# Spreading the index-structure checks over the layer-0 projection loop, and preparing all scaled bias rows for layer 1 ahead of use

A Trainium2 kernel in raw Bass, reviewed for correctness before it was run.

## The reference

~~~python
import numpy as np
import jax
import jax.numpy as jnp
def _softmax(x, axis=-1):
    return jax.nn.softmax(x, axis=axis)
def _gelu(x):
    return jax.nn.gelu(x, approximate=True)
def _silu(x):
    return jax.nn.silu(x)
def _sigmoid(x):
    return jax.nn.sigmoid(x)
def _layernorm(x, axis=-1, eps=1e-05):
    m = jnp.mean(x, axis=axis, keepdims=True)
    v = jnp.var(x, axis=axis, keepdims=True)
    return (x - m) / jnp.sqrt(v + eps)
def _scatter_add(tgt, idx, src, axis=0):
    return tgt.at[idx].add(src)
def _segment_sum(src, seg, n):
    return jax.ops.segment_sum(src, seg, n)
kernel_name = 'mk_gnn_preln_d2_gnn_r32_1cfdfe'
def setup_inputs(seed: int=0):
    np.random.seed(seed)
    _w = jnp.asarray
    def _rec_inputs():
        import jax
        import jax.numpy as jnp
        _gk = jax.random.key(seed)
        x = -0.000202 + 1 * jax.random.normal(jax.random.fold_in(_gk, 1), (3125, 128), jnp.float32)
        _s = jax.random.randint(jax.random.fold_in(_gk, 2), (25000,), 0, 3125, jnp.int32)
        _d = jax.random.randint(jax.random.fold_in(_gk, 3), (25000,), 0, 3125, jnp.int32)
        _loop = jnp.arange(3125, dtype=jnp.int32)
        src = jnp.concatenate([_s, _d, _loop])
        dst = jnp.concatenate([_d, _s, _loop])
        _o = jnp.argsort(dst, stable=True)
        src = src[_o]
        dst = dst[_o]
        edge_attr_32 = 0.000196303 + 1.00016 * jax.random.normal(jax.random.fold_in(_gk, 11), (53125, 32), jnp.float32)
        return (x, src, dst, edge_attr_32)
    x, src, dst, edge_attr_32 = _rec_inputs()
    def _L0_gnn_setup():
        import jax, jax.numpy as jnp
        import numpy as np
        N_NODES = 50000
        N_EDGES = 25000
        IN_F = 128
        OUT_F = 128
        HEADS = 8
        HEAD_DIM = OUT_F // HEADS
        EDGE_F = 32
        key = jax.random.key(seed)
        ks = jax.random.split(key, 14)
        s = lambda fan_in: 1.0 / np.sqrt(fan_in)
        return {'node_features': jax.random.normal(ks[0], (N_NODES, IN_F), jnp.float32), 'edge_index': jax.random.randint(ks[1], (2, N_EDGES), 0, N_NODES, jnp.int64), 'edge_features': jax.random.normal(ks[2], (N_EDGES, EDGE_F), jnp.float32), 'Wq': jax.random.uniform(ks[3], (IN_F, OUT_F), jnp.float32, -s(IN_F), s(IN_F)), 'bq': jnp.zeros((OUT_F,), jnp.float32), 'Wk': jax.random.uniform(ks[4], (IN_F, OUT_F), jnp.float32, -s(IN_F), s(IN_F)), 'bk': jnp.zeros((OUT_F,), jnp.float32), 'Wv': jax.random.uniform(ks[5], (IN_F, OUT_F), jnp.float32, -s(IN_F), s(IN_F)), 'bv': jnp.zeros((OUT_F,), jnp.float32), 'We': jax.random.uniform(ks[6], (EDGE_F, HEADS), jnp.float32, -s(EDGE_F), s(EDGE_F)), 'be': jnp.zeros((HEADS,), jnp.float32), 'Wo': jax.random.uniform(ks[7], (OUT_F, OUT_F), jnp.float32, -s(OUT_F), s(OUT_F)), 'bo': jnp.zeros((OUT_F,), jnp.float32)}
    _L0_gnn_all = _L0_gnn_setup()
    _L0_gnn_in = {k: v for k, v in _L0_gnn_all.items() if k in ('Wq', 'bq', 'Wk', 'bk', 'Wv', 'bv', 'We', 'be', 'Wo', 'bo')}
    del _L0_gnn_all
    def _L1_gnn_setup():
        import jax, jax.numpy as jnp
        import numpy as np
        EPS = 1e-15
        MAX_TANH_ARG = 1.0 - 1e-05
        def logmap0(x):
            norm = jnp.linalg.norm(x, axis=-1, keepdims=True)
            norm_c = jnp.clip(norm, EPS, MAX_TANH_ARG)
            scale = jnp.arctanh(norm_c) / jnp.maximum(norm, EPS)
            return scale * x
        def expmap0(v):
            norm = jnp.linalg.norm(v, axis=-1, keepdims=True)
            scale = jnp.tanh(norm) / jnp.maximum(norm, EPS)
            return scale * v
        key = jax.random.key(seed)
        k1, k2, k3, k4 = jax.random.split(key, 4)
        N, E, D_IN, D_OUT = (50000, 18750, 128, 128)
        x = jax.random.uniform(k1, (N, D_IN), dtype=jnp.float32)
        edge_index = jax.random.randint(k2, (2, E), 0, N, dtype=jnp.int32)
        W = jax.random.normal(k3, (D_OUT, D_IN), dtype=jnp.float32) / np.sqrt(D_IN)
        b = jax.random.normal(k4, (D_OUT,), dtype=jnp.float32) * 0.01
        return {'x': x, 'edge_index': edge_index, 'W': W, 'b': b}
    _L1_gnn_all = _L1_gnn_setup()
    _L1_gnn_in = {k: v for k, v in _L1_gnn_all.items() if k in ('W', 'b')}
    del _L1_gnn_all
    return {'x': x, 'src': src, 'dst': dst, 'edge_attr_32': edge_attr_32, 'L0_gnn_Wq': _L0_gnn_in['Wq'], 'L0_gnn_bq': _L0_gnn_in['bq'], 'L0_gnn_Wk': _L0_gnn_in['Wk'], 'L0_gnn_bk': _L0_gnn_in['bk'], 'L0_gnn_Wv': _L0_gnn_in['Wv'], 'L0_gnn_bv': _L0_gnn_in['bv'], 'L0_gnn_We': _L0_gnn_in['We'], 'L0_gnn_be': _L0_gnn_in['be'], 'L0_gnn_Wo': _L0_gnn_in['Wo'], 'L0_gnn_bo': _L0_gnn_in['bo'], 'L1_gnn_W': _L1_gnn_in['W'], 'L1_gnn_b': _L1_gnn_in['b']}
def reference(x, src, dst, edge_attr_32, L0_gnn_Wq, L0_gnn_bq, L0_gnn_Wk, L0_gnn_bk, L0_gnn_Wv, L0_gnn_bv, L0_gnn_We, L0_gnn_be, L0_gnn_Wo, L0_gnn_bo, L1_gnn_W, L1_gnn_b):
    import jax
    import jax.numpy as jnp
    def _L0_gnn_ref(node_features, edge_index, edge_features, Wq, bq, Wk, bk, Wv, bv, We, be, Wo, bo):
        import jax, jax.numpy as jnp
        import numpy as np
        N_NODES = 50000
        N_EDGES = 25000
        IN_F = 128
        OUT_F = 128
        HEADS = 8
        HEAD_DIM = OUT_F // HEADS
        EDGE_F = 32
        n_nodes = node_features.shape[0]
        n_edges = edge_index.shape[1]
        sources, targets = (edge_index[0], edge_index[1])
        scale = HEAD_DIM ** (-0.5)
        Q = (node_features @ Wq + bq).reshape(n_nodes, HEADS, HEAD_DIM)
        K = (node_features @ Wk + bk).reshape(n_nodes, HEADS, HEAD_DIM)
        V = (node_features @ Wv + bv).reshape(n_nodes, HEADS, HEAD_DIM)
        Q_t = Q[targets]
        K_s = K[sources]
        V_s = V[sources]
        scores = jnp.sum(Q_t * K_s, axis=-1) * scale
        scores = scores + (edge_features @ We + be)
        max_s = jax.ops.segment_max(scores, targets, num_segments=n_nodes)
        scores = scores - max_s[targets]
        exp_s = jnp.exp(scores)
        denom = jax.ops.segment_sum(exp_s, targets, num_segments=n_nodes) + 1e-10
        probs = exp_s / denom[targets]
        weighted_V = probs[:, :, None] * V_s
        aggregated = jax.ops.segment_sum(weighted_V.reshape(n_edges, -1), targets, num_segments=n_nodes)
        return aggregated @ Wo + bo
    def _L1_gnn_ref(x, edge_index, W, b):
        import jax, jax.numpy as jnp
        import numpy as np
        EPS = 1e-15
        MAX_TANH_ARG = 1.0 - 1e-05
        def logmap0(x):
            norm = jnp.linalg.norm(x, axis=-1, keepdims=True)
            norm_c = jnp.clip(norm, EPS, MAX_TANH_ARG)
            scale = jnp.arctanh(norm_c) / jnp.maximum(norm, EPS)
            return scale * x
        def expmap0(v):
            norm = jnp.linalg.norm(v, axis=-1, keepdims=True)
            scale = jnp.tanh(norm) / jnp.maximum(norm, EPS)
            return scale * v
        num_nodes = x.shape[0]
        src, dst = (edge_index[0], edge_index[1])
        x_tangent = logmap0(x)
        h = x_tangent @ W.T + b
        ones = jnp.ones(src.shape[0], dtype=jnp.float32)
        deg = jax.ops.segment_sum(ones, dst, num_segments=num_nodes) + jax.ops.segment_sum(ones, src, num_segments=num_nodes)
        deg = jnp.maximum(deg, 1.0)
        dinv = deg ** (-0.5)
        msg = h[src] * (dinv[src] * dinv[dst])[:, None]
        out = jax.ops.segment_sum(msg, dst, num_segments=num_nodes)
        return expmap0(out)
    edge_index = jnp.stack([src, dst])
    h = jnp.maximum(_layernorm(x, axis=-1), 0.0)
    x = x + _L0_gnn_ref(h, edge_index, edge_attr_32, L0_gnn_Wq, L0_gnn_bq, L0_gnn_Wk, L0_gnn_bk, L0_gnn_Wv, L0_gnn_bv, L0_gnn_We, L0_gnn_be, L0_gnn_Wo, L0_gnn_bo)
    h = jnp.maximum(_layernorm(x, axis=-1), 0.0)
    x = x + _L1_gnn_ref(h, edge_index, L1_gnn_W, L1_gnn_b)
    return x
_drawn_inputs = setup_inputs
def setup_inputs(seed=0):
    import zlib
    import numpy as np
    out = dict(_drawn_inputs(seed))
    spreads = {'L0_gnn_bq': (0.0, 0.8),
     'L0_gnn_bk': (0.0, 2.0),
     'L0_gnn_bv': (0.0, 0.1),
     'L0_gnn_be': (0.0, 2.0),
     'L0_gnn_bo': (0.0, 0.1)}
    factors = {'L0_gnn_Wq': 7.679, 'L0_gnn_Wk': 7.372, 'L1_gnn_b': 22.938}
    for name, (base, spread) in spreads.items():
        noise = np.random.default_rng([zlib.crc32(name.encode()), seed]).standard_normal(out[name].shape)
        drawn = base * np.exp(spread * noise) if base else spread * noise
        out[name] = jnp.asarray(drawn.astype(out[name].dtype))
    for name, factor in factors.items():
        out[name] = (out[name] * factor).astype(out[name].dtype)
    return out
~~~

## The kernel before

This version passed the check below.

Parts that the change does not touch are left out, as marked.

~~~python
from contextlib import ExitStack
import numpy as np
import concourse.bass as bass
from concourse import mybir
F32 = mybir.dt.float32
BF16 = mybir.dt.bfloat16
F16 = mybir.dt.float16
I32 = mybir.dt.int32
ALU = mybir.AluOpType
ACT = mybir.ActivationFunctionType
AX_X = mybir.AxisListType.X
P = 128
N = 3125
NT = 25
NPAD = NT * P
E = 53125
T = 13
GE = P * T
GROUPS = -(-E // GE)
H = 8
DH = 16
D = 128
EF = 32
C = H * (DH + 1)
HT = H * T
BIG = -1.0e30
EPS_LN = 1e-5
ATANH_MAX = 1.0 - 1e-5
SERIES_BELOW = 0.125
HI, LO = 50, 64
PCH = 5
CH = [(0, 4), (4, 8), (8, 12), (12, 13)]
NCH = len(CH)
TA = CH[2][1]
class Steps:
    def __init__(self, nc, eng, sem, base):
        self.nc, self.eng, self.sem, self.base, self.k = nc, eng, sem, base, 0
    def mark(self, ins):
        self.k += 1
        ins.then_inc(self.sem, 1)
    def sync(self):
        self.eng.wait_ge(self.sem, self.base + self.k)
    def then(self, ins):
# ... lines 44 to 52 left out
NA = 11
NB = 5
N1 = 15
DG = GROUPS // 2
W = 32
ROW0 = [min(max(round((t + 0.5) * P * N / E - W / 2), 0), P - W) for t in range(T)]
BANKS = [(0, 4), (4, 8), (8, 12), (12, 16), (16, 20), (20, 24), (24, NT)]
HALVES = [(0, 4), (4, 7)]
ROUND = 12582912.0
SC = H + C + 1
TILES = GROUPS * T
NE = 14
NN = 2
# ... lines 66 to 80 left out
def build(nc, x, src_t, dst_t, dst_before, dst_after, dst_first, dst_run, src_run, attr, wqkv, bqkv, we, be, wo, bo, w1t, b1,
          ident_in, iota_in, imj_in, out):
    q_tab = nc.dram_tensor("q_tab", (NPAD, D), F32, kind="Internal").ap()
    kv_tab = nc.dram_tensor("kv_tab", (NPAD, 2 * D), F32, kind="Internal").ap()
    x2_tab = nc.dram_tensor("x2_tab", (NPAD, D + 1), F32, kind="Internal").ap()
    hs_tab = nc.dram_tensor("hs_tab", (NPAD, D), F32, kind="Internal").ap()
    dinv_tab = nc.dram_tensor("dinv_tab", (NPAD, 1), F32, kind="Internal").ap()
    od_tab = nc.dram_tensor("od_tab", (NPAD, 1), F32, kind="Internal").ap()
    state_tab = nc.dram_tensor("state_tab", (NPAD, SC), F32, kind="Internal").ap()
    sum_tab = nc.dram_tensor("sum_tab", (NPAD, D), F32, kind="Internal").ap()
    line_tab = nc.dram_tensor("line_tab", (2 * GROUPS, P), F32, kind="Internal").ap()
    with ExitStack() as ctx:
        def sb(name, shape, dt=F32):
            return ctx.enter_context(nc.sbuf_tensor(name, shape, dt))
        def pb(name, shape, dt=F32):
            return ctx.enter_context(nc.psum_tensor(name, shape, dt))
        def sem(name):
            return ctx.enter_context(nc.semaphore(name))
# ... lines 99 to 154 left out
        S = sb("S", [P, 2, T, P])
        ST = sb("ST", [P, 2, T, P])
# ... lines 157 to 172 left out
        R = sb("R", [P, 2, C + 1])
        fb = sb("fb", [P, H])
        rden = sb("rden", [P, H])
        agn = sb("agn", [P, D])
        agT = sb("agT", [P, D])
        x2 = sb("x2", [P, 2, D + 1])
        od_t = sb("od_t", [P, NT])
        v2 = sb("v2", [P, 2, NT])
        y2 = sb("y2", [P, 2, NT])
        t2 = sb("t2", [P, 2, NT])
        hsq = sb("hsq", [P, 2, D])
        hsr = sb("hsr", [P, D])
        ss_t = sb("ss_t", [P, NT])
        dinv_t = sb("dinv_t", [P, NT])
        sm = sb("sm", [P, 8, NT])
        rat = sb("rat", [P, NT])
        lnv = sb("lnv", [P, NT])
        b1d = sb("b1d", [P, 2, D])
        hs_t = qkv[:].rearrange("p a c d -> p (a c d)")[:, 0:NT * D].rearrange("p (n d) -> p n d", d=D)
        y_out = b1d
        ss = sb("ss", [P, 1])
        sm1 = sb("sm1", [P, 4])
        th = sb("th", [P, 1])
        nrm = sb("nrm", [P, 1])
        src_run_i = sb("src_run_i", [P, DG, T], I32)
        run_row = sb("run_row", [P, DG, T])
        def place(tile, at, n=DG * T):
            return tile[:, at * DG * T:at * DG * T + n]
        def runs(words):
            return words.rearrange("p (g t) -> p g t", g=DG)
        early = S[:, 1].rearrange("p t e -> p (t e)")
        dst_run_i = runs(place(early, 1)).bitcast(I32)
        row0 = runs(place(early, 2))
        late = bwd_reset8[:].rearrange("p g h t -> p (g h t)")
        src_hi = runs(place(late, 0))
        src_key = runs(place(late, 1))
        iota_key = place(late, 2, NT * W // 2).bitcast(F16)
        zeros_b = place(late, 4, 256)[0:1, :].bitcast(BF16)
        oh_keys = [ST[:].rearrange("p a t e -> p (a t e)").bitcast(BF16),
                   fwd_reset8[:].rearrange("p g h t -> p (g h t)").bitcast(BF16)]
        def oh_key(t):
            at = t % 7 * NT * W
            return oh_keys[t // 7][:, at:at + NT * W]
        oh_node = wv[:].rearrange("p t c -> p (t c)").bitcast(BF16)[:, 0:T * P].rearrange("p (t k) -> p t k", t=T)
        counts = xt[:, :, 0:D]
        checks = S[:, 0].rearrange("p t e -> p (t e)")[:, 0:2 * GROUPS * T + GROUPS + 2 + 2 * DG * T]
        faults = sb("faults", [P, 1])
        faults_row = sb("faults_row", [1, P])
        orderly_i = sb("orderly_i", [1, 1], I32)
        e_query = kv[:, 0, 0, 0:D]
        e_kv = kv[:, 0, 1, :]
        e_old = kv[:, 0, 2, 0:SC]
        e_new = kv[:, 0, 3, 0:SC]
        e_prod = kv[:, 0, 4, 0:D]
        same_dst, same_src, far_dst, dst_rep, src_rep = [ST[:, 0, i, :] for i in range(5)]
        sc_rep = S[:, 0, 0:H, :]
        sc_seen = S[:, 1, 0:H, :]
        e_wv = wv[:, 0, :]
        e_attr = attr_s[0:EF, 0, 3, :]
        e_idx = sb("e_idx", [P, 2], I32)
        e_ids = sb("e_ids", [P, 2])
# ... lines 234 to 367 left out
        turned = [ps_f, ps_c]
        def h1_of(i):
            bank = [ps_q[0], ps_q[1], ps_s[0], ps_s[1], ps_b, ps_r, turned[1]][i // 4]
            return bank[:, i % 4 * D:(i % 4 + 1) * D]
        def known(g):
            return isinstance(g, int)
        def orderly(eng, passed):
            wait_apart(eng, s_orderly, 1, passed)
            return eng.to_reg(eng.value_load(orderly_i[0:1, 0:1], min_val=0, max_val=1))
        @block.sync
        def _(sp):
# ... lines 379 to 404 left out
            sp.dma_start(line[:], line_tab.partition_broadcast(H)).then_inc(s_line, 16)
            sp.wait_ge(s_base, 1)
            sp.wait_ge(s_tab[0], 32 * 3)
            sp.wait_ge(s_tab[1], 32 * 2)
# ... lines 409 to 411 left out
            def load_edges(g, b):
                if not (known(g) and g < 2):
                    wait_apart(sp, s_bias, g - 1, (s_base, 1))
                sp.dma_start(attr_s[:, b, 0:3, :],
                             attr[bass.ds(g, 1), 0:3 * P, :].rearrange("o (k p) e -> p (o k) e", p=P)).then_inc(s_attr[b], 16)
# ... lines 417 to 419 left out
                if not (known(g) and g < 2):
                    wait_apart(sp, s_qt, NCH * (g - 1), (s_base, 1))
                sp.dma_start(qwin[:, b, :], q_tab[bass.ds(w, P), :]).then_inc(s_qwin[b], 16)
            def load_nodes(g, b):
                w = base_of(g)
                if not (known(g) and g < 2):
                    wait_apart(sp, s_x2, 2 * g - 2, (s_base, 1))
                sp.dma_start(xwin[:, b, 0:D], x[bass.ds(w, P), :]).then_inc(s_xwin[b], 16)
            def store_nodes(g, b):
                w = base_of(g)
                wait_apart(sp, s_x2, 2 * g + 2, (s_base, 1))
                if not (known(g) and g == 0):
                    wait_apart(sp, s_x2st, 16 * g, (s_base, 1))
                sp.dma_start(x2_tab[bass.ds(w, P), :], x2[:, b, :]).then_inc(s_x2st, 16)
            in_order = orderly(sp, (s_base, 1))
# ... lines 435 to 454 left out
            with sp.Else():
# ... lines 456 to 459 left out
                with sp.Fori(0, TILES) as k:
                    wait_apart(sp, s_e_idx, 2 * k + 2, (s_base, 1))
                    sp.dma_start(e_attr, attr.rearrange("g (t e) p -> (g t) e p", e=EF)[bass.ds(k, 1)]
                                 .rearrange("o e p -> e (o p)")).then_inc(s_e_attr, 16)
                sp.wait_ge(s_e_put[0], 16 * TILES)
                sp.wait_ge(s_e_put[1], 16 * TILES)
                with sp.Fori(0, NT) as n:
                    sp.dma_start(e_old, state_tab[bass.ds(n * P, P), :]).then_inc(s_n_got, 16)
                    sp.dma_start(e_kv[:, 0:D], x[bass.ds(n * P, P), :]).then_inc(s_n_got, 16)
                    wait_apart(sp, s_n_x2, 2 * n + 2, (s_base, 1))
                    sp.dma_start(x2_tab[bass.ds(n * P, P), :], x2[:, 0, :]).then_inc(s_n_put, 16)
                    wait_apart(sp, s_n_put, 16 * n + 16, (s_base, 1))
                sp.dma_start(od_t[:], od_tab.rearrange("(p n) o -> p (n o)", n=NT)).then_inc(s_odl, 16)
            for c in range(NT // PCH):
                rows = slice(PCH * c, PCH * c + PCH)
                sp.dma_start(xt[:, rows, :], node_rows(x2_tab)[:, rows, :]).then_inc(s_x2l[c], 16)
            sp.wait_ge(s_dinv, 1)
            sp.dma_start(dinv_tab.rearrange("(p n) o -> p (n o)", n=NT), dinv_t[:]).then_inc(s_dvst, 16)
            for c in range(NT // PCH):
                rows = slice(PCH * c, PCH * c + PCH)
                sp.wait_ge(s_hs, PCH * (c + 1))
                sp.dma_start(node_rows(hs_tab)[:, rows, :], hs_t[:, rows, :]).then_inc(s_hsst, 16)
            sp.wait_ge(s_dvst, 16)
            def load_window(g, b):
                w = base_of(g)
                if not (known(g) and g < 2):
                    wait_apart(sp, s_y1, g - 1, (s_base, 1))
                sp.dma_start(xwin[:, b, 0:D], x2_tab[bass.ds(w, P), 0:D]).then_inc(s_xw1[b], 16)
                sp.dma_start(xwin[:, b, D:D + 1], dinv_tab[bass.ds(w, P), :]).then_inc(s_xw1[b], 16)
            def store_out(g, b):
                w = base_of(g)
                wait_apart(sp, s_y1, g + 1, (s_base, 1))
                if not (known(g) and g == 0):
                    wait_apart(sp, s_yst, 16 * g, (s_base, 1))
                sp.dma_start(out[bass.ds(w, P), :], y_out[:, b, :]).then_inc(s_yst, 16)
            with sp.If_eq(in_order, 1):
                load_window(0, 0)
# ... lines 497 to 504 left out
            with sp.Else():
# ... lines 506 to 509 left out
                def node_tile(n, rows=P):
                    sp.dma_start(e_old[:, 0:D], sum_tab[bass.ds(n * P, P), :]).then_inc(s_n_got1, 16)
                    sp.dma_start(xwin[:, 0, 0:D], x2_tab[bass.ds(n * P, P), 0:D]).then_inc(s_n_got1, 16)
                    sp.dma_start(xwin[:, 0, D:D + 1], dinv_tab[bass.ds(n * P, P), :]).then_inc(s_n_got1, 16)
                    wait_apart(sp, s_n_y1, n + 1, (s_base, 1))
                    sp.dma_start(out[bass.ds(n * P, rows), :], y_out[0:rows, 0, :]).then_inc(s_n_put1, 16)
                    wait_apart(sp, s_n_put1, 16 * n + 16, (s_base, 1))
                with sp.Fori(0, NT - 1) as n:
                    node_tile(n)
# ... lines 519 to 568 left out
            with pool.Else():
                pool.wait_ge(s_e_init1, 16 * NT)
                with pool.Fori(0, TILES) as k:
                    wait_apart(pool, s_e_idx1, 2 * k + 2, (s_tab[0], 32 * 3))
                    pool.indirect_dma_start(out=e_kv[:, 0:D], out_offset=None, in_=hs_tab, in_offset=at(1)).then_inc(s_e_got1[0], 16)
                    pool.indirect_dma_start(out=e_old[:, 0:D], out_offset=None, in_=sum_tab, in_offset=at(0))\
                        .then_inc(s_e_got1[1], 16)
                    wait_apart(pool, s_e_new1, k + 1, (s_tab[0], 32 * 3))
                    pool.indirect_dma_start(out=sum_tab, out_offset=at(0), in_=e_new[:, 0:D], in_offset=None)\
                        .then_inc(s_e_put1, 16)
        @block.vector
        def _(dve):
            V = nc.vector
            pre = Steps(nc, dve, s_dv0, 0)
            pre.mark(V.memset(ones_row[:], 1.0))
            V.memset(zero_rows[:], 0.0).then_inc(s_zero, 1)
            pre.mark(V.memset(c1[:], BIG))
            pre.mark(V.memset(c2[:], BIG))
            pre.mark(V.memset(R[:], 0.0))
            pre.mark(V.memset(wv[:], 1.0))
            def set_idx(g, b, ready):
                V.tensor_copy(idx[:, b, :], src_i[:, g, :] if known(g) else
                              src_i[:, bass.ds(g, 1), :].rearrange("p g t -> p (g t)")).then_inc(ready, 1)
            def stats(st, arrived):
                for c in range(NT // PCH):
                    dve.wait_ge(arrived[c], 16)
                    for i in range(PCH * c, PCH * c + PCH):
                        st.mark(V.bn_stats(st6[:, i, :], xt[:, i, 0:D]))
                    if c:
                        for i in range(PCH * (c - 1), PCH * c):
                            st.mark(V.bn_aggr(mv[:, i, :], st6[:, i, :]))
                    st.sync()
                for i in range(NT - PCH, NT):
                    st.mark(V.bn_aggr(mv[:, i, :], st6[:, i, :]))
# ... lines 603 to 608 left out
            pre.then(V.tensor_scalar(bqkv_s[:, 0:D], bqkv_s[:, 0:D], DH ** -0.5, None, ALU.mult))
            def norm_tile(i):
                if i >= 4:
                    dve.wait_ge(s_xnT, i - 3)
                V.tensor_scalar(xn[:, i % 4, :], xt[:, i, 0:D], mv[:, i, 0:1], rs_a[:, i:i + 1],
                                ALU.subtract, ALU.mult).then_inc(s_xn, 1)
            def qkv_tile(i):
                c = i // PCH
                dve.wait_ge(s_qkvp, i + 1)
                if i % PCH == 0 and c >= 2:
                    dve.wait_ge(s_tab[c % 2], 32 * (c // 2))
                V.tensor_tensor(qkv[:, c % 2, i % PCH, :], ps_q[i % 2][:, 0:3 * D], bqkv_s[:],
                                ALU.add).then_inc(s_qkv, 1)
            for i in range(3):
                norm_tile(i)
            dve.wait_ge(s_in, 16 * 18)
            set_idx(0, 0, s_idx)
            set_idx(1, 1, s_idx)
            for i in range(3):
                norm_tile(i + 3)
                qkv_tile(i)
            GT3 = [P, GROUPS, T]
            pre.then(V.tensor_copy(first_f[:], first_i[:]))
            pre.then(V.tensor_scalar(base_f[:], first_f[:], float(N - P), None, ALU.min))
            V.tensor_copy(base_i[:], base_f[:]).then_inc(s_base, 1)
            pre.mark(V.memset(delta[:, 0:1], 0.0))
            pre.mark(V.tensor_tensor(delta[:, 1:], base_f[:, 1:], base_f[:, :-1], ALU.subtract))
            pre.mark(V.tensor_tensor(dloc[:], dst_i[:], base_f[:].unsqueeze(2).to_broadcast(GT3), ALU.subtract))
            pre.sync()
            pre.then(V.tensor_scalar(fwd_mask[:], dst_i[:], float(N), None, ALU.is_lt))
            for t in range(T):
                pre.mark(V.memset(row0[:, :, t:t + 1], float(ROW0[t])))
            pre.then(V.tensor_tensor(run_row[:], dst_run_i, base_f[:, ::2].unsqueeze(2).to_broadcast([P, DG, T]),
                                     ALU.subtract))
            pre.then(V.tensor_tensor(run_row[:], run_row[:], row0, ALU.subtract))
            c0, c1_, c2_, c3 = 0, GROUPS * (T - 1), GROUPS * T, 2 * GROUPS * T
            pre.mark(V.tensor_tensor(checks[:, c0:c1_].rearrange("p (g t) -> p g t", g=GROUPS),
                                     dst_i[:, :, 1:], dst_i[:, :, :-1], ALU.is_lt))
            pre.mark(V.tensor_tensor(checks[:, c1_:c2_], dst_i[:, :, 0], before_i[:], ALU.is_lt))
            pre.mark(V.scalar_tensor_tensor(out=checks[:, c2_:c3].rearrange("p (g t) -> p g t", g=GROUPS), in0=dloc[:],
                                            scalar=float(P - 1), in1=fwd_mask[:], op0=ALU.is_gt, op1=ALU.mult))
            pre.mark(V.tensor_scalar(checks[:, c3:c3 + GROUPS], delta[:], float(P), None, ALU.is_gt))
            pre.mark(V.tensor_scalar(checks[:, c3 + GROUPS:c3 + GROUPS + 1], base_f[:, 0:1], 0.0, None, ALU.is_gt))
            c4 = c3 + GROUPS + 2
            c5 = c4 + DG * T
            pre.mark(V.tensor_scalar(checks[:, c4:c5].rearrange("p (g t) -> p g t", g=DG), run_row[:], float(W - 1), None,
                                     ALU.is_gt))
            pre.mark(V.tensor_scalar(checks[:, c5:].rearrange("p (g t) -> p g t", g=DG), run_row[:], 0.0, None, ALU.is_lt))
            pre.then(V.tensor_scalar(checks[:, c3 + GROUPS + 1:c4], base_f[:, GROUPS - 1:], float(N - P), None, ALU.is_lt))
            V.tensor_reduce(faults[:], checks, AX_X, ALU.add).then_inc(s_faults, 1)
            for i in range(3, NT):
                if i + 3 < NT:
                    norm_tile(i + 3)
                qkv_tile(i)
                if i == 8:
                    dve.wait_ge(s_faultsT, 1)
                    pre.then(V.tensor_reduce(faults_row[:, 0:1], ps_b[0:1, 0:P], AX_X, ALU.add))
                    V.tensor_scalar(orderly_i[:], faults_row[:, 0:1], 0.5, None, ALU.is_lt).then_inc(s_orderly, 1)
            pre.mark(V.tensor_tensor(ofirst[:], first_f[:], base_f[:], ALU.subtract))
            pre.mark(V.tensor_tensor(part_reset[:, 0, :], dst_i[:, :, T - 1], before_i[:], ALU.not_equal))
            pre.mark(V.tensor_tensor(part_reset[:, 1, :], dst_i[:, :, 0], after_i[:], ALU.not_equal))
            pre.mark(V.tensor_tensor(fwd_reset[:, :, 1:], dst_i[:, :, 1:], dst_i[:, :, :-1], ALU.not_equal))
            pre.mark(V.memset(fwd_reset[:, :, 0:1], 1.0))
            pre.mark(V.tensor_tensor(bwd_reset[:, :, :-1], dst_i[:, :, 1:], dst_i[:, :, :-1], ALU.not_equal))
            pre.mark(V.memset(bwd_reset[:, :, T - 1:T], 1.0))
            pre.mark(V.tensor_tensor(fwd_mask[:], dst_i[:], before_i[:].unsqueeze(2).to_broadcast(GT3), ALU.not_equal))
            pre.then(V.tensor_tensor(bwd_mask[:], dst_i[:], after_i[:].unsqueeze(2).to_broadcast(GT3), ALU.not_equal))
            V.tensor_scalar(nloc[:], dloc[:], -1.0, None, ALU.mult).then_inc(s_nloc, 1)
            V.tensor_scalar(part_reset[:], part_reset[:], BIG, None, ALU.mult).then_inc(s_part, 1)
            V.tensor_scalar(fwd_reset[:], fwd_reset[:], BIG, None, ALU.mult).then_inc(s_reset, 1)
            V.tensor_scalar(bwd_reset[:], bwd_reset[:], BIG, None, ALU.mult).then_inc(s_reset, 1)
            pre.mark(V.tensor_scalar(fwd_mask[:], fwd_mask[:], BIG, None, ALU.mult))
            pre.then(V.tensor_scalar(bwd_mask[:], bwd_mask[:], BIG, None, ALU.mult))
            def col(tile, g):
# ... lines 683 to 685 left out
            def shift_matrix(g, b, used, ready):
                if not (known(g) and g < 2):
                    dve.wait_ge(used, g - 1)
                V.tensor_scalar(shift[:, b, :], imj[:], col(delta, g), None, ALU.is_equal).then_inc(ready, 1)
            def edge_one_hots(g, b, ready, t0):
                V.tensor_tensor(S[:, b, t0:T, :], col3(dloc, g)[:, t0:T].unsqueeze(2).to_broadcast([P, T - t0, P]),
                                iota[:].unsqueeze(1).to_broadcast([P, T - t0, P]), ALU.is_equal).then_inc(ready, 1)
            shift_matrix(0, 0, None, s_S)
            edge_one_hots(0, 0, s_S, TA)
            dve.wait_ge(s_partT, 1)
            V.tensor_copy(part_rows[0:GROUPS, :], ps_b[0:GROUPS, 0:P]).then_inc(s_partrow, 1)
            V.tensor_copy(part_rows[GROUPS:, :], ps_b[GROUPS:2 * GROUPS, 0:P][:, ::-1]).then_inc(s_partrow, 1)
            pre.mark(V.tensor_copy(iota_b[:], iota[:]))
            pre.mark(V.tensor_copy(rep_hi[:], iota[:, 0:LO].unsqueeze(2).to_broadcast([P, LO, T])))
# ... lines 700 to 774 left out
            def scan_partitions_back(g, b, st):
# ... lines 776 to 779 left out
                st.then(V.tensor_tensor(dfac[:], c1[:, b, 0:1], c2[:, 0:1], ALU.subtract))
                V.tensor_scalar(dfac[:], dfac[:], 0.0, None, ALU.min).then_inc(s_dfac, 1)
            def shifted(g, b, st):
                dve.wait_ge(s_cbT, g + 1)
                st.then(V.tensor_tensor(tmp8[:], mask8(bwd_mask, g), p_c2.unsqueeze(2).to_broadcast([P, H, T]), ALU.add))
                st.then(V.tensor_tensor(tmp8[:], bx[:], tmp8[:], ALU.max))
                V.tensor_tensor(z[:], sc[:], tmp8[:], ALU.subtract).then_inc(s_z, 1)
                dve.wait_ge(s_fac, g + 1)
                V.scalar_tensor_tensor(out=facd[:], in0=ident[0:H, 0:H], scalar=fac[:], in1=ident[0:H, 0:H],
                                       op0=ALU.mult, op1=ALU.subtract).then_inc(s_facd, 1)
            def weigh(g, b):
                dve.wait_ge(s_p, g + 1)
                w4 = wv[:, :, 0:C].rearrange("p t (h e) -> p t h e", e=DH + 1)
                V.tensor_tensor(w4[:, :, :, 0:DH], kv[:, b, :, D:2 * D].rearrange("p t (h d) -> p t h d", d=DH),
                                w4[:, :, :, DH:DH + 1].to_broadcast([P, T, H, DH]), ALU.mult).then_inc(s_wv, 1)
            def combine(g, b, st, edges, more, next_st):
                dve.wait_ge(s_rc, g + 1)
# ... lines 797 to 817 left out
                V.tensor_tensor(agn[:].rearrange("p (h d) -> p h d", h=H), r3[:, :, 0:DH],
                                rden[:].unsqueeze(2).to_broadcast([P, H, DH]), ALU.mult).then_inc(s_agn, 1)
            def new_rows(g, b):
                dve.wait_ge(s_o, g + 1)
# ... lines 822 to 830 left out
            def step(g, b, edges=True, nodes=True, more=True, far=True):
                A = Steps(nc, dve, s_dA, NA * g)
                B = Steps(nc, dve, s_dB, NB * (g - 1))
# ... lines 834 to 856 left out
            def tile_ids(k, st, idx_ready, rep_ready):
                V.tensor_copy(e_idx[:, 0:1], dst_i[:].rearrange("p g t -> p (g t)")[:, bass.ds(k, 1)]).then_inc(idx_ready, 1)
                V.tensor_copy(e_idx[:, 1:2], src_i[:].rearrange("p g t -> p (g t)")[:, bass.ds(k, 1)]).then_inc(idx_ready, 1)
                dve.wait_ge(idx_ready, 2 * k + 2)
# ... lines 861 to 863 left out
            def edge_tile(k):
# ... lines 865 to 875 left out
                st.then(V.tensor_tensor(e_sc[:], e_sc[:], ps_b[:, 0:H], ALU.add))
                V.tensor_copy(sc_rep, e_sc[:].unsqueeze(2).to_broadcast([P, H, P])).then_inc(s_e_sc, 1)
                dve.wait_ge(s_e_scT, k + 1)
                for i in range(2):
# ... lines 880 to 882 left out
                st.then(V.tensor_tensor(e_new[:, 0:H], e_old[:, 0:H], e_max[:], ALU.max))
                V.tensor_tensor(e_exp[:, 0, :], e_old[:, 0:H], e_new[:, 0:H], ALU.subtract).then_inc(s_e_z, 1)
                V.tensor_tensor(e_exp[:, 1, :], e_sc[:], e_new[:, 0:H], ALU.subtract).then_inc(s_e_z, 1)
                dve.wait_ge(s_e_exp, k + 1)
                w3 = e_wv[:, 0:C].rearrange("p (h e) -> p h e", h=H)
                old3 = e_old[:, H:H + C].rearrange("p (h e) -> p h e", h=H)
                new3 = e_new[:, H:H + C].rearrange("p (h e) -> p h e", h=H)
                V.tensor_copy(w3[:, :, DH:DH + 1], e_exp[:, 1, :].unsqueeze(2)).then_inc(s_e_wv, 1)
                V.tensor_tensor(w3[:, :, 0:DH], e_kv[:, D:2 * D].rearrange("p (h d) -> p h d", h=H),
                                e_exp[:, 1, :].unsqueeze(2).to_broadcast([P, H, DH]), ALU.mult).then_inc(s_e_wv, 1)
                st.then(V.tensor_tensor(new3, old3, e_exp[:, 0, :].unsqueeze(2).to_broadcast([P, H, DH + 1]), ALU.mult))
                dve.wait_ge(s_e_sum, k + 1)
# ... lines 895 to 901 left out
            def node_tile(n):
# ... lines 903 to 907 left out
                V.tensor_tensor(agn[:].rearrange("p (h d) -> p h d", h=H), old3[:, :, 0:DH],
                                rden[:].unsqueeze(2).to_broadcast([P, H, DH]), ALU.mult).then_inc(s_n_agn, 1)
                dve.wait_ge(s_n_o, n + 1)
                V.tensor_tensor(x2[:, 0, 0:D], ps_f[:, D:2 * D], e_kv[:, 0:D], ALU.add).then_inc(s_n_x2, 1)
# ... lines 912 to 958 left out
            M_ = Steps(nc, dve, s_dM, 0)
# ... lines 960 to 977 left out
            rsqrt(M_, y2[:], v2[:], t2[:])
            V.tensor_copy(dinv_t[:], y2[:, 1, :]).then_inc(s_dinv, 1)
            for i in range(NT):
                if i >= 4:
                    dve.wait_ge(s_xn2T, i - 3)
                V.tensor_scalar(xn[:, i % 4, :], xt[:, i, 0:D], mv[:, i, 0:1], y2[:, 0, i:i + 1],
                                ALU.subtract, ALU.mult).then_inc(s_xn2, 1)
                if i:
                    square_norm(i - 1)
# ... lines 987 to 996 left out
            M_.then(V.reciprocal(t_, t_))
            V.scalar_tensor_tensor(out=rat[:], in0=nc_, scalar=2.0, in1=t_, op0=ALU.mult, op1=ALU.mult).then_inc(s_nc, 1)
            for k in (1.0 / 5, 1.0 / 3, 1.0):
                M_.then(V.tensor_tensor(ser, ser, q_, ALU.mult))
                M_.then(V.tensor_scalar(ser, ser, k, None, ALU.add))
            M_.then(V.tensor_tensor(ser, ser, nc_, ALU.mult))
            dve.wait_ge(s_ln, 1)
            M_.then(V.scalar_tensor_tensor(out=t_, in0=lnv[:], scalar=-0.5, in1=ser, op0=ALU.mult, op1=ALU.add))
            M_.then(V.scalar_tensor_tensor(out=t_, in0=nc_, scalar=SERIES_BELOW, in1=t_, op0=ALU.is_lt, op1=ALU.mult))
            M_.then(V.scalar_tensor_tensor(out=at_, in0=lnv[:], scalar=0.5, in1=t_, op0=ALU.mult, op1=ALU.add))
            M_.then(V.tensor_tensor(a_, at_, y_, ALU.mult))
            M_.then(V.tensor_tensor(a_, a_, y2[:, 1, :], ALU.mult))
            dve.wait_ge(s_h1, NT)
            for i in range(NT):
                dve.wait_ge(s_b1d, i + 1)
                V.scalar_tensor_tensor(out=hs_t[:, i, :], in0=h1_of(i), scalar=a_[:, i:i + 1], in1=b1d[:, i % 2, :],
                                       op0=ALU.mult, op1=ALU.add).then_inc(s_hs, 1)
            V.memset(R[:, 1, :], 0.0).then_inc(s_R1, 1)
            v_, y_, t_, a_ = [sm1[:, i:i + 1] for i in range(4)]
            def shift1(g, b):
                if not (known(g) and g < 2):
                    dve.wait_ge(s_agg1, g - 1)
                V.tensor_scalar(shift[:, b, :], imj[:], col(delta, g), None, ALU.is_equal).then_inc(s_shift1, 1)
            def run_one_hots(n, t):
                if t == 0 and not (known(n) and n == 0):
                    dve.wait_ge(s_cnt, 2 * n)
                V.tensor_scalar(oh_key(t), iota_key, run_col(src_key, n, t), None, ALU.is_equal).then_inc(s_ohr, 1)
                V.tensor_scalar(oh_node[:, t, :], iota_b[:], run_col(src_hi, n, t), None, ALU.is_equal).then_inc(s_ohr, 1)
            def run_col(tile, n, t):
                flat_ = tile.rearrange("p g t -> p (g t)")
                return flat_[:, n * T + t:n * T + t + 1] if known(n) else flat_[:, bass.ds(n * T + t, 1)]
# ... lines 1028 to 1087 left out
        def _(act):
            A = nc.scalar
# ... lines 1090 to 1097 left out
            def one_hots(g, b, chunks):
                if 0 in chunks and not (known(g) and g < 2):
                    act.wait_ge(s_agg, g - 1)
                for c in chunks:
# ... lines 1102 to 1105 left out
                    act.wait_ge(s_Sab, TA * g + t1)
                    A.activation(S[:, b, t0:t1, :], S[:, b, t0:t1, :], ACT.Relu, bias=1.0, scale=-1.0).then_inc(s_Sa, 1)
            def turn_copies(g, b, chunks):
                if 0 in chunks and not (known(g) and g < 2):
                    act.wait_ge(s_qt, NCH * (g - 1))
                for c in chunks:
                    t0, t1 = CH[c]
                    w = (t1 - t0) * P
                    act.wait_ge(s_stp, NCH * g + c + 1)
                    A.copy(ST[:, b, t0:t1, :].rearrange("p t e -> p (t e)"), ps_s[c % 2][:, 0:w]).then_inc(s_st, 1)
            def agg_copy(g):
                act.wait_ge(s_agTp, g + 1)
# ... lines 1118 to 1155 left out
                    step(2 * n + 2, 0)
                step(GROUPS - 1, 1, more=False)
                agg_copy(GROUPS - 1)
            with act.Else():
                with act.Fori(0, TILES) as k:
                    wait_apart(act, s_e_z, 2 * k + 2, (s_reset, 2))
                    A.activation(e_exp[:], e_exp[:], ACT.Exp).then_inc(s_e_exp, 1)
                with act.Fori(0, NT) as n:
                    wait_apart(act, s_n_agTp, n + 1, (s_reset, 2))
                    A.copy(agT[:], ps_f[:, 0:D]).then_inc(s_n_agT, 1)
            for i in range(NT):
                act.wait_ge(s_xn2T, i + 1)
                if i >= 2:
                    act.wait_ge(s_h1, i - 1)
                A.activation(hT[:, i % 2, :], turned[i % 2][:, 0:D], ACT.Relu).then_inc(s_h2T, 1)
            act.wait_ge(s_dinv, 1)
            for i in range(2):
                A.activation(b1d[:, i, :], b1_s[:], ACT.Copy, scale=dinv_t[:, i:i + 1]).then_inc(s_b1d, 1)
            act.wait_ge(s_nc, 1)
            A.activation(lnv[:], rat[:], ACT.Ln, bias=1.0).then_inc(s_ln, 1)
            for i in range(2, NT):
                act.wait_ge(s_hs, i - 1)
                A.activation(b1d[:, i % 2, :], b1_s[:], ACT.Copy, scale=dinv_t[:, i:i + 1]).then_inc(s_b1d, 1)
            def norm_part(g):
                act.wait_ge(s_norm1, g + 1)
                A.activation(th[:], nrm[:], ACT.Tanh).then_inc(s_th1, 1)
            def one_hots1(n, j):
                if not (known(n) and n < 2):
                    act.wait_ge(s_agg1, 2 * n - 2)
                g = 2 * n + 1
                for t0, t1 in CH:
                    for t in range(t0, t1):
                        A.activation(S[:, j, t, :], iota[:], ACT.Abs, bias=nloc[:, g, t:t + 1] if known(g) else
                                     nloc[:, bass.ds(g, 1), t:t + 1].rearrange("p g t -> p (g t)")).then_inc(s_Sab, 1)
                    act.wait_ge(s_Sab, TA * GROUPS + T * n + t1)
                    A.activation(S[:, j, t0:t1, :], S[:, j, t0:t1, :], ACT.Relu, bias=1.0, scale=-1.0).then_inc(s_S1, 1)
            def count_copies(n, k):
                if k == 0 and not (known(n) and n == 0):
# ... lines 1194 to 1225 left out
        def _(pe):
            M = nc.tensor
            pe.wait_ge(s_w, 16 * 3)
            def turn_tile(i):
                pe.wait_ge(s_xn, i + 1)
                if i >= 2:
                    pe.wait_ge(s_hT, i - 1)
                M.transpose(ps_s[i % 2][:, 0:D], xn[:, i % 4, :], ident[:]).then_inc(s_xnT, 1)
            turn_tile(0)
            for i in range(NT):
                if i + 1 < NT:
                    turn_tile(i + 1)
                pe.wait_ge(s_hT, i + 1)
                if i >= 2:
                    pe.wait_ge(s_qkv, i - 1)
                M.matmul(ps_q[i % 2][:, 0:3 * D], hT[:, i % 2, :], wqkv_s[:], start=True, stop=True).then_inc(s_qkvp, 1)
                if i == 6:
                    pe.wait_ge(s_in, 16 * 18)
                    pe.wait_ge(s_faults, 1)
                    M.transpose(ps_b[0:1, 0:P], faults[:], ident[:]).then_inc(s_faultsT, 1)
            pe.wait_ge(s_part, 1)
            M.transpose(ps_b[0:2 * GROUPS, 0:P], part_reset[:].rearrange("p k g -> p (k g)"), ident[:]).then_inc(s_partT, 1)
            def turn(g, b, chunks):
                for c in chunks:
                    t0, t1 = CH[c]
                    if t1 <= TA:
                        pe.wait_ge(s_Sa, (NCH - 1) * g + c + 1)
                    else:
                        pe.wait_ge(s_S, 2 * g + 2)
                    if not (known(g) and g == 0 and c < 2):
                        pe.wait_ge(s_st, NCH * g + c - 1)
                    for t in range(t0, t1):
# ... lines 1258 to 1350 left out
            with pe.Else():
                past = (s_part, 1)
                with pe.Fori(0, TILES) as k:
# ... lines 1354 to 1357 left out
                    M.matmul(ps_b[:, 0:H], ones_row[:], be_s[:], start=True, stop=False)
                    M.matmul(ps_b[:, 0:H], e_attr, we4[0:EF, 0:H], start=False, stop=True).then_inc(s_e_bias, 1)
                    wait_apart(pe, s_e_sc, k + 1, past)
                    for h in range(H):
# ... lines 1362 to 1378 left out
            for i in range(NT):
                if i + 1 < NT:
                    turn_node(i + 1)
                pe.wait_ge(s_h2T, i + 1)
                M.matmul(h1_of(i), hT[:, i % 2, :], w1_s[:], start=True, stop=True).then_inc(s_h1, 1)
            def count(n):
                if not (known(n) and n == 0):
# ... lines 1386 to 1390 left out
                for k, (i0, i1) in enumerate(HALVES):
                    for t in range(T):
                        if k == 0 and t % 4 == 0:
                            pe.wait_ge(s_ohr, 2 * T * n + 2 * min(t + 4, T))
                        for (h0, h1), bank in zip(BANKS[i0:i1], count_banks[i0:i1]):
                            mm = M.matmul(bank[:, 0:(h1 - h0) * P].rearrange("p (h e) -> p h e", e=P)
# ... lines 1397 to 1421 left out
            with pe.If_eq(in_order, 1):
                pe.wait_ge(s_hs, NT)
                count(0)
                pair(0, 0)
# ... lines 1426 to 1438 left out
def kernel(**inputs):
# ... lines 1440 to 1475 left out
    aps = {k: nc.dram_tensor(f"in_{k}", v.shape, mybir.dt.from_np(v.dtype), kind="ExternalInput").ap()
           for k, v in ins.items()}
    out = nc.dram_tensor("out", (N, D), F32, kind="ExternalOutput").ap()
# ... lines 1479 to 1482 left out
~~~

## The change

The vector engine used to compute window bases, local rows and the orderliness checks in one stalled block after three projection tiles. They are now cut into small steps, one per projection tile, so that each step's self-wait is hidden behind the next tile's work, and the fault transpose and its reduction move later to match. In layer 1 the scalar engine now prepares all 25 bias rows scaled by `dinv` inside its relu loop. They go into the idle `ST` buffer instead of a two-slot ring that waited on `s_hs`, and `y_out` gets a buffer of its own.

~~~diff
--- before.py
+++ after.py
@@ -186,11 +186,10 @@
         dinv_t = sb("dinv_t", [P, NT])
         sm = sb("sm", [P, 8, NT])
         rat = sb("rat", [P, NT])
         lnv = sb("lnv", [P, NT])
-        b1d = sb("b1d", [P, 2, D])
+        y_out = sb("y_out", [P, 2, D])
         hs_t = qkv[:].rearrange("p a c d -> p (a c d)")[:, 0:NT * D].rearrange("p (n d) -> p n d", d=D)
-        y_out = b1d
         ss = sb("ss", [P, 1])
         sm1 = sb("sm1", [P, 4])
         th = sb("th", [P, 1])
         nrm = sb("nrm", [P, 1])
@@ -214,8 +213,9 @@
             at = t % 7 * NT * W
             return oh_keys[t // 7][:, at:at + NT * W]
         oh_node = wv[:].rearrange("p t c -> p (t c)").bitcast(BF16)[:, 0:T * P].rearrange("p (t k) -> p t k", t=T)
         counts = xt[:, :, 0:D]
+        b1d = ST[:].rearrange("p a t e -> p (a t e)")[:, 0:NT * D].rearrange("p (n d) -> p n d", d=D)
         checks = S[:, 0].rearrange("p t e -> p (t e)")[:, 0:2 * GROUPS * T + GROUPS + 2 + 2 * DG * T]
         faults = sb("faults", [P, 1])
         faults_row = sb("faults_row", [1, P])
         orderly_i = sb("orderly_i", [1, 1], I32)
@@ -580,8 +580,10 @@
         def _(dve):
             V = nc.vector
             pre = Steps(nc, dve, s_dv0, 0)
             pre.mark(V.memset(ones_row[:], 1.0))
+            for t in range(T):
+                pre.mark(V.memset(row0[:, :, t:t + 1], float(ROW0[t])))
             V.memset(zero_rows[:], 0.0).then_inc(s_zero, 1)
             pre.mark(V.memset(c1[:], BIG))
             pre.mark(V.memset(c2[:], BIG))
             pre.mark(V.memset(R[:], 0.0))
@@ -623,48 +625,57 @@
                 norm_tile(i)
             dve.wait_ge(s_in, 16 * 18)
             set_idx(0, 0, s_idx)
             set_idx(1, 1, s_idx)
-            for i in range(3):
-                norm_tile(i + 3)
-                qkv_tile(i)
             GT3 = [P, GROUPS, T]
-            pre.then(V.tensor_copy(first_f[:], first_i[:]))
-            pre.then(V.tensor_scalar(base_f[:], first_f[:], float(N - P), None, ALU.min))
-            V.tensor_copy(base_i[:], base_f[:]).then_inc(s_base, 1)
-            pre.mark(V.memset(delta[:, 0:1], 0.0))
-            pre.mark(V.tensor_tensor(delta[:, 1:], base_f[:, 1:], base_f[:, :-1], ALU.subtract))
-            pre.mark(V.tensor_tensor(dloc[:], dst_i[:], base_f[:].unsqueeze(2).to_broadcast(GT3), ALU.subtract))
-            pre.sync()
-            pre.then(V.tensor_scalar(fwd_mask[:], dst_i[:], float(N), None, ALU.is_lt))
-            for t in range(T):
-                pre.mark(V.memset(row0[:, :, t:t + 1], float(ROW0[t])))
-            pre.then(V.tensor_tensor(run_row[:], dst_run_i, base_f[:, ::2].unsqueeze(2).to_broadcast([P, DG, T]),
-                                     ALU.subtract))
-            pre.then(V.tensor_tensor(run_row[:], run_row[:], row0, ALU.subtract))
             c0, c1_, c2_, c3 = 0, GROUPS * (T - 1), GROUPS * T, 2 * GROUPS * T
-            pre.mark(V.tensor_tensor(checks[:, c0:c1_].rearrange("p (g t) -> p g t", g=GROUPS),
-                                     dst_i[:, :, 1:], dst_i[:, :, :-1], ALU.is_lt))
-            pre.mark(V.tensor_tensor(checks[:, c1_:c2_], dst_i[:, :, 0], before_i[:], ALU.is_lt))
-            pre.mark(V.scalar_tensor_tensor(out=checks[:, c2_:c3].rearrange("p (g t) -> p g t", g=GROUPS), in0=dloc[:],
-                                            scalar=float(P - 1), in1=fwd_mask[:], op0=ALU.is_gt, op1=ALU.mult))
-            pre.mark(V.tensor_scalar(checks[:, c3:c3 + GROUPS], delta[:], float(P), None, ALU.is_gt))
-            pre.mark(V.tensor_scalar(checks[:, c3 + GROUPS:c3 + GROUPS + 1], base_f[:, 0:1], 0.0, None, ALU.is_gt))
-            c4 = c3 + GROUPS + 2
-            c5 = c4 + DG * T
-            pre.mark(V.tensor_scalar(checks[:, c4:c5].rearrange("p (g t) -> p g t", g=DG), run_row[:], float(W - 1), None,
-                                     ALU.is_gt))
-            pre.mark(V.tensor_scalar(checks[:, c5:].rearrange("p (g t) -> p g t", g=DG), run_row[:], 0.0, None, ALU.is_lt))
-            pre.then(V.tensor_scalar(checks[:, c3 + GROUPS + 1:c4], base_f[:, GROUPS - 1:], float(N - P), None, ALU.is_lt))
-            V.tensor_reduce(faults[:], checks, AX_X, ALU.add).then_inc(s_faults, 1)
-            for i in range(3, NT):
+            c4, c5 = c3 + GROUPS + 2, c3 + GROUPS + 2 + DG * T
+            def structure(i):
+                pre.sync()
+                if i == 2:
+                    pre.mark(V.tensor_copy(first_f[:], first_i[:]))
+                if i == 3:
+                    pre.mark(V.tensor_scalar(base_f[:], first_f[:], float(N - P), None, ALU.min))
+                    pre.mark(V.memset(delta[:, 0:1], 0.0))
+                if i == 4:
+                    V.tensor_copy(base_i[:], base_f[:]).then_inc(s_base, 1)
+                    pre.mark(V.tensor_tensor(delta[:, 1:], base_f[:, 1:], base_f[:, :-1], ALU.subtract))
+                    pre.mark(V.tensor_tensor(run_row[:], dst_run_i, base_f[:, ::2].unsqueeze(2).to_broadcast([P, DG, T]),
+                                             ALU.subtract))
+                if i == 5:
+                    pre.mark(V.tensor_tensor(dloc[:], dst_i[:], base_f[:].unsqueeze(2).to_broadcast(GT3), ALU.subtract))
+                if i == 6:
+                    pre.mark(V.tensor_tensor(run_row[:], run_row[:], row0, ALU.subtract))
+                    pre.mark(V.tensor_scalar(fwd_mask[:], dst_i[:], float(N), None, ALU.is_lt))
+                if i == 7:
+                    pre.mark(V.tensor_tensor(checks[:, c0:c1_].rearrange("p (g t) -> p g t", g=GROUPS),
+                                             dst_i[:, :, 1:], dst_i[:, :, :-1], ALU.is_lt))
+                if i == 8:
+                    pre.mark(V.tensor_tensor(checks[:, c1_:c2_], dst_i[:, :, 0], before_i[:], ALU.is_lt))
+                    pre.mark(V.tensor_scalar(checks[:, c4:c5].rearrange("p (g t) -> p g t", g=DG), run_row[:], float(W - 1),
+                                             None, ALU.is_gt))
+                if i == 9:
+                    pre.mark(V.scalar_tensor_tensor(out=checks[:, c2_:c3].rearrange("p (g t) -> p g t", g=GROUPS),
+                                                    in0=dloc[:], scalar=float(P - 1), in1=fwd_mask[:], op0=ALU.is_gt,
+                                                    op1=ALU.mult))
+                if i == 10:
+                    pre.mark(V.tensor_scalar(checks[:, c5:].rearrange("p (g t) -> p g t", g=DG), run_row[:], 0.0, None,
+                                             ALU.is_lt))
+                    pre.mark(V.tensor_scalar(checks[:, c3:c3 + GROUPS], delta[:], float(P), None, ALU.is_gt))
+                    pre.mark(V.tensor_scalar(checks[:, c3 + GROUPS:c3 + GROUPS + 1], base_f[:, 0:1], 0.0, None, ALU.is_gt))
+                    pre.mark(V.tensor_scalar(checks[:, c3 + GROUPS + 1:c4], base_f[:, GROUPS - 1:], float(N - P), None,
+                                             ALU.is_lt))
+                if i == 11:
+                    V.tensor_reduce(faults[:], checks, AX_X, ALU.add).then_inc(s_faults, 1)
+                if i == 20:
+                    dve.wait_ge(s_faultsT, 1)
+                    pre.then(V.tensor_reduce(faults_row[:, 0:1], ps_b[0:1, 0:P], AX_X, ALU.add))
+                    V.tensor_scalar(orderly_i[:], faults_row[:, 0:1], 0.5, None, ALU.is_lt).then_inc(s_orderly, 1)
+            for i in range(NT):
                 if i + 3 < NT:
                     norm_tile(i + 3)
                 qkv_tile(i)
-                if i == 8:
-                    dve.wait_ge(s_faultsT, 1)
-                    pre.then(V.tensor_reduce(faults_row[:, 0:1], ps_b[0:1, 0:P], AX_X, ALU.add))
-                    V.tensor_scalar(orderly_i[:], faults_row[:, 0:1], 0.5, None, ALU.is_lt).then_inc(s_orderly, 1)
+                structure(i)
             pre.mark(V.tensor_tensor(ofirst[:], first_f[:], base_f[:], ALU.subtract))
             pre.mark(V.tensor_tensor(part_reset[:, 0, :], dst_i[:, :, T - 1], before_i[:], ALU.not_equal))
             pre.mark(V.tensor_tensor(part_reset[:, 1, :], dst_i[:, :, 0], after_i[:], ALU.not_equal))
             pre.mark(V.tensor_tensor(fwd_reset[:, :, 1:], dst_i[:, :, 1:], dst_i[:, :, :-1], ALU.not_equal))
@@ -1008,9 +1019,9 @@
             M_.then(V.tensor_tensor(a_, a_, y2[:, 1, :], ALU.mult))
             dve.wait_ge(s_h1, NT)
             for i in range(NT):
                 dve.wait_ge(s_b1d, i + 1)
-                V.scalar_tensor_tensor(out=hs_t[:, i, :], in0=h1_of(i), scalar=a_[:, i:i + 1], in1=b1d[:, i % 2, :],
+                V.scalar_tensor_tensor(out=hs_t[:, i, :], in0=h1_of(i), scalar=a_[:, i:i + 1], in1=b1d[:, i, :],
                                        op0=ALU.mult, op1=ALU.add).then_inc(s_hs, 1)
             V.memset(R[:, 1, :], 0.0).then_inc(s_R1, 1)
             v_, y_, t_, a_ = [sm1[:, i:i + 1] for i in range(4)]
             def shift1(g, b):
@@ -1167,16 +1178,13 @@
                 act.wait_ge(s_xn2T, i + 1)
                 if i >= 2:
                     act.wait_ge(s_h1, i - 1)
                 A.activation(hT[:, i % 2, :], turned[i % 2][:, 0:D], ACT.Relu).then_inc(s_h2T, 1)
-            act.wait_ge(s_dinv, 1)
-            for i in range(2):
+                if i == 0:
+                    act.wait_ge(s_dinv, 1)
                 A.activation(b1d[:, i, :], b1_s[:], ACT.Copy, scale=dinv_t[:, i:i + 1]).then_inc(s_b1d, 1)
             act.wait_ge(s_nc, 1)
             A.activation(lnv[:], rat[:], ACT.Ln, bias=1.0).then_inc(s_ln, 1)
-            for i in range(2, NT):
-                act.wait_ge(s_hs, i - 1)
-                A.activation(b1d[:, i % 2, :], b1_s[:], ACT.Copy, scale=dinv_t[:, i:i + 1]).then_inc(s_b1d, 1)
             def norm_part(g):
                 act.wait_ge(s_norm1, g + 1)
                 A.activation(th[:], nrm[:], ACT.Tanh).then_inc(s_th1, 1)
             def one_hots1(n, j):
@@ -1238,9 +1246,9 @@
                 pe.wait_ge(s_hT, i + 1)
                 if i >= 2:
                     pe.wait_ge(s_qkv, i - 1)
                 M.matmul(ps_q[i % 2][:, 0:3 * D], hT[:, i % 2, :], wqkv_s[:], start=True, stop=True).then_inc(s_qkvp, 1)
-                if i == 6:
+                if i == 15:
                     pe.wait_ge(s_in, 16 * 18)
                     pe.wait_ge(s_faults, 1)
                     M.transpose(ps_b[0:1, 0:P], faults[:], ident[:]).then_inc(s_faultsT, 1)
             pe.wait_ge(s_part, 1)
~~~

## The check

The check is the build for the chip, then a run in the instruction-level simulator with its race detector on. The run must end, and the outputs must be finite and agree with the reference within bounds. The ways it can end:

A. it passes
B. a data race: two accesses to the same memory (SBUF, PSUM or DRAM) that nothing orders, a PSUM bank conflict among them
C. a semaphore race: a wait that different increments can meet, or an increment or clear that is not ordered with a wait and can change what the wait sees
D. deadlock or hang: instructions wait on each other for ever, whether the build finds the cycle, the simulator stops, or the run times out
E. NaN or inf turns up in an output or on the way
F. wrong values: finite, but they differ from the reference by more than the check allows
G. a read of memory that was never written or still holds another tile's data, or an access out of bounds
H. the build refuses the kernel: no space, an operand or instruction that the hardware rules do not allow, or a check of the builder such as low-precision accumulation
I. the chip stops the program with an error

## The review, before the run

**`b1d` over `ST` (most risk).** The view takes NT*D = 3200 words of the 2*13*128 = 3328 in `ST`, so it fits.
- Earlier users: ACT's `turn_copies` write `ST` and PE matmuls read it in layer 0. In the fallback branch, DVE writes `same_dst` and its neighbours there. ACT's first bias write follows `act.wait_ge(s_xn2T, i + 1)`, a PE increment issued after all layer-0 PE work, and `act.wait_ge(s_dinv, 1)`, a DVE increment after all layer-0 DVE work. Both are ordered.
- Readers: DVE waits `s_b1d >= i + 1` and reads slot `i`. One engine makes 25 increments in order, and each slot is written once, so dropping the `s_hs` back-pressure is correct.
- Next writer: `oh_key(t)` for t < 7 covers words 0 to 2800. `run_one_hots` is defined after the hs loop, so DVE itself writes there later. By then it has waited for all 25 ACT writes, and the earlier reads are its own in a strict FIFO. This is a write after reads, not a read of fresh data.

**ACT running ahead.** Without the `s_hs` waits, `one_hots1` for n = 0 and 1 may write `S` while DVE is still in the hs loop. The last layer-0 readers of `S` are PE matmuls before `s_xn2T`. The hs loop touches PSUM, `a_`, `b1d` and `hs_t` (which lies in `qkv`), not `S`. Count copies into `xt` still depend on PE's `count`, which waits `s_hs` NT.

**ACT waits.** `s_dinv` is raised before DVE's xn2 loop, so it is already met when the first `s_xn2T` arrives. `s_nc` and `s_ln` keep their order. No cycle.

**`y_out`.** It is the same size as the old `b1d`, so SBUF use does not grow. Its store waits are unchanged.

**`structure(i)`.** Each call begins with `pre.sync()`, so anything marked at an earlier i is complete.
- `first_f` at 2, `base_f` at 3.
- `delta`, `run_row` and `base_i` at 4.
- `dloc` at 5; `run_row - row0` and `fwd_mask` at 6.
- Checks at 7 to 10, reduction at 11.

No step reads a value produced in its own step, except at 20, where `pre.then` closes it.

**Coverage of `checks`.** With GROUPS = 32 and DG*T = 208 the pieces are 0–384, 384–416, 416–832, 832–864, 864, 865, 866–1074 and 1074–1282. Every word is written before `tensor_reduce`, and 1282 fits in 1664.

**`row0` moved to the start.** It occupies words 416–624 of `S[:, 1]`; `dst_run_i`, loaded by DMA, occupies 208–416. They are disjoint. ACT's one-hots over `S[:, 1]` take `nloc` as bias, which DVE produces only after the loop. The 13 extra marks are counted by the same `Steps` object, and no shown wait on `s_dv0` uses a fixed number from another engine.

**Fault handshake.** PE waits `s_faults` at its i = 15, after issuing matmuls 0 to 15. DVE raises it at 11, needing of PE only `s_qkvp >= 12`. PE's own needs by then are `s_xn >= 17` (DVE trip 13) and `s_qkv >= 14` (DVE trip 13). DVE waits `s_faultsT` at 20. No cycle. `ps_b` is next written by PE after `s_part`, which DVE raises after its reduction.

**`s_base` and `s_orderly` later.** SP's shown `s_base` wait comes after the line load, and its orderly read comes after the table-store waits. The other engines' `passed` pairs (`s_tab[0]` at 96, `s_part`, `s_reset`) suggest their reads also follow the projection loop. So DVE's `s_tab` waits at i = 10, 15 and 20 should not depend on `s_orderly`.

**Numerics.** The same operations run on the same operands, so nothing shifts.

**Least trusted:** the reuse of `ST` for `b1d` and then `oh_key`, because parts of its users are not shown.

A 86%, B 6%, C 1%, D 3%, E 1%, F 1%, G 1%, H 1%, I 0%

Forecast: A.

## The result

The version failed with a data race.

~~~text
RaceCondition: Single-core race (core 0)
WRITE(ST) without proper synchronization with prior op READ(ST) which is DVE instruction #1587, but this WRITE is only synchronized with DVE instructions through #1586.
Prior Instruction I-2612 : DVE TensorScalarPtr wait:S[s_b1d]>=1 out=[dt.float32@qkv_set:[[3840, 128], [1, 128]]] in=[dt.float32@ps_q0_set:[[512, 128], [1, 128]], dt.float32@sm_set+175:[[200, 128], [1, 1]], dt.float32@ST_set:[[3328, 128], [1, 128]]] op0=AluOpType.mult reverse0=False op1=AluOpType.add reverse1=False apply_transpose=False is_tensor_scalar_addr=False is_scalar_tensor_tensor=True is_tensor_tensor_scan=False negate_second_output=False  update:S[s_hs]++1
Current Instruction I-2664 : DVE TensorScalarPtr out=[dt.bfloat16@ST_set:[[6656, 128], [1, 800]]] in=[dt.float16@bwd_reset8_set+832:[[6656, 128], [1, 800]], dt.float32@bwd_reset8_set+208:[[3328, 128], [1, 1]]] op0=AluOpType.is_equal reverse0=False op1=AluOpType.bypass reverse1=False apply_transpose=False is_tensor_scalar_addr=False is_scalar_tensor_tensor=False is_tensor_tensor_scan=False negate_second_output=False  update:S[s_ohr]++1
~~~

## The repair

A later version passed the same check. Against the failing version:

~~~diff
--- before.py
+++ after.py
@@ -1017,18 +1017,19 @@
             M_.then(V.scalar_tensor_tensor(out=at_, in0=lnv[:], scalar=0.5, in1=t_, op0=ALU.mult, op1=ALU.add))
             M_.then(V.tensor_tensor(a_, at_, y_, ALU.mult))
             M_.then(V.tensor_tensor(a_, a_, y2[:, 1, :], ALU.mult))
             dve.wait_ge(s_h1, NT)
             for i in range(NT):
                 dve.wait_ge(s_b1d, i + 1)
                 V.scalar_tensor_tensor(out=hs_t[:, i, :], in0=h1_of(i), scalar=a_[:, i:i + 1], in1=b1d[:, i, :],
                                        op0=ALU.mult, op1=ALU.add).then_inc(s_hs, 1)
             V.memset(R[:, 1, :], 0.0).then_inc(s_R1, 1)
+            dve.wait_ge(s_hs, NT)
             v_, y_, t_, a_ = [sm1[:, i:i + 1] for i in range(4)]
             def shift1(g, b):
                 if not (known(g) and g < 2):
                     dve.wait_ge(s_agg1, g - 1)
                 V.tensor_scalar(shift[:, b, :], imj[:], col(delta, g), None, ALU.is_equal).then_inc(s_shift1, 1)
             def run_one_hots(n, t):
                 if t == 0 and not (known(n) and n == 0):
                     dve.wait_ge(s_cnt, 2 * n)
                 V.tensor_scalar(oh_key(t), iota_key, run_col(src_key, n, t), None, ALU.is_equal).then_inc(s_ohr, 1)
~~~

## Why

**The fault.** The change turns `b1d` into a view of `ST`: `b1d = ST[:].rearrange("p a t e -> p (a t e)")[:, 0:NT * D]...`. `ST` already had a layer-1 user on the vector engine. `oh_keys[0]` is the same buffer seen as bf16, and `oh_key(t)` for t below 7 takes 800 bf16 elements at `t % 7 * NT * W`, which is words 400t to 400t+400. The seven keys cover words 0 to 2800, so they lie over `b1d` slots 0 to 21.

**The two accesses.**
- The prior instruction waits `S[s_b1d]>=1`, writes `qkv_set` at offset 0 and takes its scalar at `sm_set+175`. Since `sm` is `[P, 8, NT]`, 175 is row 7, column 0. This is trip i = 0 of the hs loop, which reads `b1d[:, 0, :]`, words 0 to 128 of `ST`.
- The current instruction writes 800 bf16 elements from the start of `ST`. Its input `bwd_reset8_set+832` in float16 is `iota_key` (2 × 208 words), and its scalar `bwd_reset8_set+208` is column 0 of `src_key`. This is `oh_key(0)` of `run_one_hots` with n * T + t = 0, and its words 0 to 400 cover slots 0 to 2 and part of slot 3.

**Why nothing orders them.** Both run on DVE, and program order alone does not satisfy the checker. The hs operations announce completion only through `.then_inc(s_hs, 1)`. SP and PE wait on `s_hs`, but no DVE line shown does. The first one-hots have no reuse wait either, because the guard reads `if t == 0 and not (known(n) and n == 0)`.

The message says DVE is synchronized "through #1586", one short of the read at #1587. That fits the preceding `M_.then(...)`, which computes `a_` and appears to wait for itself, as the last point at which DVE had waited for its own work.

**Why the earlier version passed.** There `b1d` was its own two-slot buffer. ACT refilled it behind `act.wait_ge(s_hs, i - 1)`, and `oh_key` never overlapped it. DVE did later write `y_out`, which was the same buffer. An order for that plausibly came through PE, which waits `pe.wait_ge(s_hs, NT)`, but the lines that would show it are left out.

**The repair.** It adds one line, `dve.wait_ge(s_hs, NT)`, after `V.memset(R[:, 1, :], 0.0)`. In the lines shown only the hs loop raises `s_hs`, once in each of its 25 trips. The value 25 therefore means that every read of `b1d` has completed. The line stands before the layer-1 helpers in straight-line code, so it covers the `oh_key` writes of `run_one_hots` and DVE's later writes in either branch. This is a real ordering and no mere silencing: the later writes cannot start until the reads have ended. It cannot hang, because the 25 increments come from DVE instructions already issued.

**What is not involved.** The `structure(i)` split, the moved `row0` memsets, PE's `i == 15`, the separate `y_out` and ACT's early bias rows are untouched by the repair, and the later version passed with them.

**Not settled.** The runs do not show the fallback branch being taken, so whether it has a similar conflict is not settled. The views `same_dst` to `src_rep`, whose uses are left out, also lie in `ST`.

## On a chip

Harm on a chip is unlikely, though no run shown tests it: the Trainium skill ("PSUM — Partial Sum Buffer") gives VectorE a strict FIFO queue, and the code puts 24 further hs operations and a memset between the reported read and the overwrite. The Trainium skill ("VectorE: DVE Perf Modes") measures stale data between two DVE operations for a read after a write, and there one intervening DVE operation removed it. It gives no measurement for a later operation's write after an earlier operation's read, so the absence of harm is an inference.

## The review in hindsight

The review found the exact pair and then dismissed it: "By then it has waited for all 25 ACT writes, and the earlier reads are its own in a strict FIFO. This is a write after reads, not a read of fresh data." It took queue order on one engine as enough for the race detector when the hazard is a write after a read, and named no wait for the end of the reads to support that. The wait on `s_b1d` orders ACT's writes before DVE's reads; it says nothing about when those reads end.

The code showed the gap. The hs operations increment only `s_hs`, and the shown waits on it belong to SP (`sp.wait_ge(s_hs, PCH * (c + 1))`), PE (`pe.wait_ge(s_hs, NT)`) and, before the change, ACT. The `n == 0` guard in `run_one_hots` skips the only reuse wait there. The kernel's `Steps` class, with its `sync` calls, already shows DVE waiting for itself where its own operations depend on each other.

The review named this reuse as the least trusted place but blamed left-out users, and gave B only 6%. Both ends of the race were in lines it had worked through.

## What to carry to other kernels

When a temporary is moved into a shared buffer, list the next writer of those bytes and find the wait or explicit drain that proves the last reader has finished, even when reader and writer are compute instructions on the same engine. A semaphore that announces the data is ready does not announce that it has been consumed. Look for the completion increment of the reading instruction, or of a later compute instruction on its engine, and for a wait on it in the writer's stream, directly or through another engine; on the same engine an explicit drain between the two serves too. Check first-trip exemptions such as `n == 0` again whenever the buffer's earlier user changes.
